# A change to a kernel

A Trainium2 kernel in raw Bass. Each change is traced through the code before it is run; then its result is given, and at the end why.

## The inputs

The reference program's inputs, by name, type and shape:

~~~text
x: float32 [50000, 256]
src: int32 [25000]
dst: int32 [25000]
edge_attr_3: float32 [25000, 3]
L0_gnn_W: float32 [8, 256, 256]
L0_gnn_att_src: float32 [8, 256]
L0_gnn_att_dst: float32 [8, 256]
L0_gnn_bias_gat: float32 [8, 256]
L0_gnn_gate_weights: float32 [8]
L0_gnn_ln_gamma: float32 [256]
L0_gnn_ln_beta: float32 [256]
L0_gnn_Wo: float32 [256, 256]
L0_gnn_bo: float32 [256]
L1_gnn_W1: float32 [3, 128]
L1_gnn_b1: float32 [128]
L1_gnn_W2: float32 [128, 1]
L1_gnn_b2: float32 [1]
L1_gnn_Wc: float32 [256, 256]
L1_gnn_bc: float32 [256]
~~~

## The kernel

This version passes the check below. Parts that the changes do not touch are left out, as marked.

~~~python
from contextlib import ExitStack
import numpy as np
import concourse.bass as bass
from concourse import mybir
FP32 = mybir.dt.float32
FP32R = mybir.dt.float32r
BF16 = mybir.dt.bfloat16
I32 = mybir.dt.int32
ALU = mybir.AluOpType
ACT = mybir.ActivationFunctionType
AX = mybir.AxisListType
P = 128
N = 50000
E = 25000
D = 256
A = D // P
H = 8
TB = 4
BLK = TB * P
EB = -(-E // BLK)
EP = EB * BLK
ET = EP // P
NB = 2 * -(-N // (2 * BLK))
NT = NB * TB
K = 14
C = EP // K
CT = C // P
SP_ROWS = H * K
RP = SP_ROWS + K
ROW = D + 4
# ... lines 31 to 34 left out
LAST_BASE = N - BLK
def pipeline(eng, units, unroll, depth, steps):
    most = max(lag for lag, _ in steps)
    head = unroll * (-(-(most + depth) // unroll))
    whole = units // unroll * unroll
    def peeled(turn):
        for lag, fn in steps:
            g = turn - lag
            if 0 <= g < units:
                fn(g, g % unroll, g // unroll)
    for turn in range(head):
        peeled(turn)
    with eng.Fori(head // unroll, whole // unroll) as j:
        for r in range(unroll):
            for lag, fn in steps:
                fn(j * unroll + (r - lag), (r - lag) % unroll, j + (r - lag) // unroll)
    for turn in range(whole, units + most):
        peeled(turn)
def wait_reuse(eng, sem, count):
    if not isinstance(count, int) or count > 0:
        eng.wait_ge(sem, count)
def hold(eng, sem, count, gate):
    if not isinstance(count, int):
        eng.wait_ge(sem, count)
        eng.sem_inc(gate, 1)
    elif count > 0:
        eng.wait_ge(sem, count)
def build(nc, x, edge_index_cols, edge_dst_cols, edge_next_cols, dst_runs, edge_attr_t,
          W, att_src, att_dst, bias_gat, gate_weights, gamma_cols, beta_cols, Wo, bo,
          W1, b1, W2, b2, Wc, bc, out, dbg=None):
    diff_t = nc.dram_tensor("diff_t", (EB, P, A * BLK), FP32).ap()
    scores = nc.dram_tensor("scores", (2 * H, EP), FP32).ap()
    edge_pre = nc.dram_tensor("edge_pre", (1, EP), FP32).ap()
    same_row = nc.dram_tensor("same_row", (K, C), BF16).ap()
    last_of = nc.dram_tensor("last_of", (N, 1), I32).ap()
    gat_tab = nc.dram_tensor("gat_tab", (EP, ROW), FP32).ap()
    x1_tab = nc.dram_tensor("x1_tab", (N, ROW), FP32).ap()
    gcn_tab = nc.dram_tensor("gcn_tab", (EP, ROW), FP32).ap()
    ctx = ExitStack()
    with ctx:
        def sb(name, shape, dt=FP32, stack=ctx):
            return stack.enter_context(nc.sbuf_tensor(name, shape, dt))
        used = []
        def sem(name):
            used.append(nc.alloc_semaphore(name))
            return used[-1]
        bank = [ctx.enter_context(nc.psum_tensor(f"bank{i}", [P, 512], FP32)) for i in range(8)]
        sp_gate = sem("sp_gate")
        pool_gate = sem("pool_gate")
        dve_gate = sem("dve_gate")
# ... lines 85 to 91 stand in the diff
        out_bias = sb("out_bias", [P, D])
        bc_parts = sb("bc_parts", [3, D], BF16)
# ... lines 94 to 126 left out
        SL = 4
# ... lines 128 to 142 left out
        with ExitStack() as ph:
# ... lines 144 to 176 left out
            with nc.Block() as block:
                @block.gpsimd
                def _(pool):
# ... lines 180 to 187 left out
                    def gather(b, s, q):
# ... lines 189 to 193 left out
                        for t in range(TB):
                            for rows, c in ((xs, t), (xd, TB + t)):
                                nc.gpsimd.indirect_dma_start(
                                    out=rows[:, s, t, :], out_offset=None, in_=x[:, :],
                                    in_offset=bass.IndirectOffsetOnAxis(ap=idx[:, s, c:c + 1], axis=0),
                                    bounds_check=N - 1, oob_is_err=False).then_inc(a_rows[s], 16)
# ... lines 200 to 202 left out
                def _(sp):
                    sp.dma_start(idx_cols[:, :, :], edge_index_cols.rearrange("p (b c) -> p b c", b=EB)).then_inc(s_idx, 16)
                    for to, of in v_loads:
                        sp.dma_start(to, of).then_inc(s_vload, 16)
                    for r in range(H + 1):
                        sp.dma_start(dseg[r * K:(r + 1) * K, :], dst_runs).then_inc(s_segload, 16)
                    def load_attr(b, s, q):
                        hold(sp, a_zps, b + 1 - SL, sp_gate)
                        sp.dma_start(attr[:, s, :], edge_attr_t[:, bass.ds(b * BLK, BLK)]).then_inc(a_attr[s], 16)
# ... lines 212 to 215 left out
                    def store_scores(b, s, q):
                        hold(sp, a_ssb, b + 1, sp_gate)
                        sp.dma_start(scores[:, bass.ds(b * BLK, BLK)], sc[:, s % 2, :]).then_inc(a_sout[s % 2], 16)
                        sp.dma_start(edge_pre[:, bass.ds(b * BLK, BLK)], pre[:, s % 2, :]).then_inc(a_sout[s % 2], 16)
# ... lines 220 to 224 left out
                def _(dve):
                    done = [0]
                    def link(ins):
                        done[0] += 1
                        ins.then_inc(s_prep, 1)
                        dve.wait_ge(s_prep, done[0])
                    def prepare():
# ... lines 232 to 244 left out
                        nc.vector.tensor_scalar(gsh[0:SP_ROWS, H:H + 1], gate_rows[0:SP_ROWS, :], gmax[0:SP_ROWS, 0:1], None,
                                                ALU.subtract).then_inc(s_gexp_in, 1)
# ... lines 247 to 266 left out
                    def evacuate(b, s, q):
# ... lines 268 to 271 left out
                        nc.vector.tensor_scalar(sc[:, s2, :], bank[5][0:2 * H, :], SLOPE, None, ALU.mult).then_inc(a_lrelu, 1)
# ... lines 273 to 315 left out
                def _(act):
                    for to, of in mlp_loads:
                        act.dma_start(to, of).then_inc(s_mlpload, 16)
# ... lines 319 to 321 left out
                    def evacuate(b, s, q):
# ... lines 323 to 326 left out
                        nc.scalar.activation(d_t[:, s, 1, :], bank[1][:, :], ACT.Copy).then_inc(a_dsb, 1)
                        act.wait_ge(a_xps, b + 1)
                        nc.scalar.activation(x_t[:, s, 0, :], bank[2][:, :], ACT.Copy)
                        nc.scalar.activation(x_t[:, s, 1, :], bank[3][:, :], ACT.Copy).then_inc(a_xsb, 1)
# ... lines 331 to 370 left out
        with s_ph as ph:
# ... lines 372 to 391 left out
            bet = sb("bet", [P, A], stack=ph)
            bet_bc = sb("bet_bc", [P, A, P], stack=ph)
# ... lines 394 to 399 stand in the diff
            none_yet = sb("none_yet", [80, N // 80], I32, stack=ph)
            dst_c = sb("dst_c", [P, ET], I32, stack=ph)
# ... lines 402 to 407 left out
            w_loads = [
                (bias_bc[:, :], bias_gat.rearrange("h d -> (h d)").partition_broadcast(P)),
# ... lines 410 to 412 left out
                (bo_row[:, :], bo.partition_broadcast(P)),
# ... lines 414 to 416 left out
            with nc.Block() as block:
                @block.sync
                def _(sp):
# ... lines 420 to 423 left out
                    for to, of in w_loads:
                        sp.dma_start(to, of).then_inc(s_wts, 16)
                    hold(sp, s_noedge, 1, sp_gate)
                    sp.dma_start(last_of.rearrange("(p c) o -> p (c o)", p=80), none_yet[:, :]).then_inc(s_nostore, 16)
                    hold(sp, s_same_in, 1, sp_gate)
                    sp.dma_start(same_row, same_bf[:, :]).then_inc(s_same_out, 16)
# ... lines 430 to 442 left out
                def _(pool):
                    done = [0]
                    def link(ins):
                        done[0] += 1
                        ins.then_inc(s_pool, 1)
                        pool.wait_ge(s_pool, done[0])
# ... lines 449 to 453 left out
                    for h in range(H):
# ... lines 455 to 457 left out
                        if h == 0:
                            link(nc.gpsimd.tensor_scalar(m1[:, :, :], wh, g, None, ALU.mult))
                            link(nc.gpsimd.tensor_scalar(bgat[:, :], bh, g, None, ALU.mult))
                        else:
                            link(nc.gpsimd.tensor_scalar(head_w[:, :, :], wh, g, None, ALU.mult))
                            link(nc.gpsimd.tensor_tensor(m1[:, :, :], m1[:, :, :], head_w[:, :, :], ALU.add))
                            link(nc.gpsimd.tensor_scalar(head_b[:, :], bh, g, None, ALU.mult))
                            link(nc.gpsimd.tensor_tensor(bgat[:, :], bgat[:, :], head_b[:, :], ALU.add))
# ... lines 466 to 471 stand in the diff
                        link(nc.gpsimd.tensor_scalar(bet_bc[:, a, :], ones[:, :], bet[:, a:a + 1], None, ALU.mult))
                    pool.sem_inc(s_wg, 1)
                    link(nc.gpsimd.tensor_copy(bc_16[:, 0, :], bc_one[:, :]))
                    link(nc.gpsimd.tensor_tensor(bc_rest[:, :], bc_one[:, :], bc_16[:, 0, :], ALU.subtract))
                    link(nc.gpsimd.tensor_copy(bc_16[:, 1, :], bc_rest[:, :]))
                    link(nc.gpsimd.tensor_tensor(bc_rest[:, :], bc_rest[:, :], bc_16[:, 1, :], ALU.subtract))
                    nc.gpsimd.tensor_copy(bc_16[:, 2, :], bc_rest[:, :]).then_inc(s_bc, 1)
                    pool.wait_ge(s_mean_sb, 1)
                    for a in range(A):
                        link(nc.gpsimd.tensor_tensor(cwo[:, a, :], wg[:, a, :], means[:, 0, :], ALU.subtract))
                    link(nc.gpsimd.tensor_tensor(out_bias[:, :], bo_row[:, :], means[:, 1, :], ALU.add))
                    pool.wait_ge(s_hi, 1)
                    link(nc.gpsimd.tensor_tensor(w_lo[:, :, :], w_sb[:, :, :], w_hi[:, :, :].bitcast(FP32), ALU.subtract))
                @block.scalar
                def _(act):
                    act.wait_ge(s_pen, 1)
                    nc.scalar.activation(pen_p[0:RP, :], same_p[0:RP, :], ACT.Identity, scale=HUGE, bias=huge_col[0:RP, 0:1]).then_inc(s_pen, 1)
                    nc.scalar.activation(pen_n[0:RP, :], same_n[0:RP, :], ACT.Identity, scale=HUGE, bias=huge_col[0:RP, 0:1]).then_inc(s_pen, 1)
                    nc.scalar.activation(same_bf[:, :], same_p[0:K, :], ACT.Copy).then_inc(s_same_in, 1)
                    act.wait_ge(s_pre_load, 16)
                    nc.scalar.activation(wpre[:, :], wpre[:, :], ACT.Exp, scale=-1.0).then_inc(s_wexp, 1)
                    nc.scalar.activation(w_hi[:, :, :], w_sb[:, :, :], ACT.Copy).then_inc(s_hi, 1)
# ... lines 494 to 508 left out
                def _(dve):
                    done = [0]
                    scans = [0]
                    def link(ins):
                        done[0] += 1
                        ins.then_inc(s_dve, 1)
                        dve.wait_ge(s_dve, done[0])
# ... lines 516 to 549 left out
                    nc.vector.tensor_tensor(run1[0:RP, :], s_edge[0:RP, :], run2[0:RP, :], ALU.subtract).then_inc(s_exp_in, 1)
                    nc.vector.tensor_tensor(work[0:RP, :], s_self[0:RP, :], run2[0:RP, :], ALU.subtract).then_inc(s_exp_in, 1)
# ... lines 552 to 559 left out
                    nc.vector.scalar_tensor_tensor(run1[0:RP, :], s_edge[0:RP, :], gate_rows[0:RP, 0:1], run2[0:RP, :],
                                                   ALU.mult, ALU.mult).then_inc(s_beta, 1)
                    for n, (j, m) in enumerate(GRP):
                        dve.wait_ge(s_cols, n + 1)
                        src = bank[2 + n % 2][:, :].rearrange("p (j r) -> p j r", r=P)
                        to = beta_cols_sb[:, :, :].rearrange("p h (k j) -> p j (h k)", j=CT)
                        nc.vector.tensor_copy(to[:, j:j + m, :], src[:, 0:m, 0:RP])
                        src = bank[4 + n % 2][:, :].rearrange("p (j r) -> p j r", r=P)
                        to = deg_inv[:, :].rearrange("p (k j) -> p j k", j=CT)
# ... lines 569 to 604 left out
                                                       ident[0:RP, 0:RP])
                        last.then_inc(s_cols, 1)
# ... lines 607 to 613 stand in the diff
        b_lo = sem("b_lo")
        b_u = sem("b_u")
# ... lines 616 to 623 left out
        b_pad = sem("b_pad")
        b_out = [sem(f"b_out{s}") for s in range(2)]
        b_idx = sem("b_idx")
# ... lines 627 to 632 stand in the diff
            acc = sb("acc", [P, 2, 2, D], stack=ph)
            gsum = sb("gsum_b", [P, 2, TB, D], stack=ph)
            pfx = sb("pfx", [P, 2, A, BLK], stack=ph)
            grow = sb("grow", [P, 2, TB, ROW], stack=ph)
            note = sb("note", [P, 2, 2 * TB], I32, stack=ph)
            with nc.Block() as block:
                @block.sync
                def _(sp):
                    def load(b, s, q):
                        hold(sp, b_lo, b - 1, sp_gate)
                        sp.dma_start(dt[:, s, :, :].rearrange("p a e -> p (a e)"),
                                     diff_t[bass.ds(b, 1), :, :].rearrange("o p c -> (o p) c")).then_inc(b_load[s], 16)
                        if isinstance(b, int) and b == 1:
                            sp.dma_start(mask[:, :], same_row.rearrange("k c -> (k c)").partition_broadcast(P)).then_inc(s_mask, 16)
                    def store(b, s, q):
                        hold(sp, b_rowsum, b + 1, sp_gate)
                        sp.dma_start(gat_tab[bass.ds(b * BLK, BLK), :].rearrange("(t p) c -> p t c", p=P),
                                     grow[:, s, :, :]).then_inc(b_out[s], 16)
                    pipeline(sp, EB, 2, 2, [(0, load), (4, store)])
                    hold(sp, b_out[0], 16 * ((EB + 1) // 2), sp_gate)
                    hold(sp, b_out[1], 16 * (EB // 2), sp_gate)
# ... lines 654 to 661 stand in the diff
                        nc.gpsimd.tensor_tensor(lo[:, s, :, :], dt[:, s, :, :], hi[:, s, :, :].bitcast(FP32), ALU.subtract
                                                ).then_inc(b_lo, 1)
                    def note_last(b, s, q):
                        hold(pool, b_noted[s], 16 * TB * q, pool_gate)
                        nc.gpsimd.tensor_copy(note[:, s, 0:TB], scatter_to[:, bass.ds(b * TB, TB)]).then_inc(b_idx, 1)
                        nc.gpsimd.tensor_copy(note[:, s, TB:2 * TB], edge_ids[:, bass.ds(b * TB, TB)]).then_inc(b_idx, 1)
                        hold(pool, b_idx, 2 * (b + 1), pool_gate)
                        for t in range(TB):
                            nc.gpsimd.indirect_dma_start(
                                out=last_of[:, :], out_offset=bass.IndirectOffsetOnAxis(ap=note[:, s, t:t + 1], axis=0),
                                in_=note[:, s, TB + t:TB + t + 1], in_offset=None,
                                bounds_check=N - 1, oob_is_err=False).then_inc(b_noted[s], 16)
                    def finish(b, s, q):
                        hold(pool, b_evac, b + 1, pool_gate)
                        nc.gpsimd.tensor_tensor(grow[:, s, :, 0:D], grow[:, s, :, 0:D],
                                                bgat[:, :].unsqueeze(1).to_broadcast([P, TB, D]), ALU.add)
                        nc.gpsimd.tensor_copy(grow[:, s, :, D:D + 1],
                                              dinv[:, bass.ds(b * TB, TB)].unsqueeze(2)).then_inc(b_rowsum, 1)
                    pipeline(pool, EB, 2, 2, [(0, split), (1, note_last), (4, finish)])
# ... lines 681 to 683 left out
                def _(act):
                    def split(b, s, q):
                        act.wait_ge(b_load[s], 16 * (q + 1))
                        wait_reuse(act, b_u, TB * NQ * (b - 1))
                        nc.scalar.activation(hi[:, s, :, :], dt[:, s, :, :], ACT.Copy).then_inc(b_hi, 1)
                    def init(b, s, q):
                        for t in range(TB):
                            act.wait_ge(b_u, TB * NQ * b + NQ * t + 1)
                            wait_reuse(act, b_sum, TB * b + t - 1)
                            for h in range(2):
                                last = nc.scalar.activation(acc[:, t % 2, h, :], bank[0][:, h * D:(h + 1) * D], ACT.Copy,
                                                            scale=beta_cols_sb[:, h, bass.ds(b * TB + t, 1)])
                            last.then_inc(b_init, 1)
                    def evacuate(b, s, q):
                        act.wait_ge(b_back, b + 1)
                        wait_reuse(act, b_out[s], 16 * q)
                        act.wait_ge(b_pad, 2)
# ... lines 701 to 706 left out
                def _(dve):
                    def accumulate(b, s, q):
                        for t in range(TB):
                            u = TB * b + t
                            for n in range(1, NQ):
# ... lines 712 to 715 left out
                                for h in range(2):
                                    if n > 1:
                                        dve.wait_ge(b_acc, 6 * u + 2 * n - 3 + h)
                                    nc.vector.scalar_tensor_tensor(
                                        acc[:, t % 2, h, :], bank[n][:, h * D:(h + 1) * D],
                                        beta_cols_sb[:, 2 * n + h, bass.ds(u, 1)], acc[:, t % 2, h, :],
                                        ALU.mult, ALU.add).then_inc(b_acc, 1)
# ... lines 723 to 736 left out
                    dve.wait_ge(b_pad, 2)
                    pipeline(dve, EB, 2, 2, [(1, accumulate), (2, scan)])
                @block.tensor
                def _(pe):
# ... lines 741 to 766 left out
                    def back(b, s, q):
                        pe.wait_ge(b_scan, b + 1)
                        wait_reuse(pe, b_evac, b)
                        for t in range(TB):
                            for a in range(A):
                                at = (t % 2) * D + a * P
                                last = nc.tensor.transpose(bank[6 + t // 2][:, at:at + P],
                                                           pfx[:, s, a, t * P:(t + 1) * P], ident[:, :])
                        last.then_inc(b_back, 1)
                    pipeline(pe, EB, 2, 2, [(1, products), (2, transpose), (3, back)])
        c_x = [sem(f"c_x{s}") for s in range(SL)]
        c_last = sem("c_last")
        c_last_rest = sem("c_last_rest")
        c_lidx = sem("c_lidx")
        c_fill = sem("c_fill")
        c_tmpl = sem("c_tmpl")
        c_rows = [sem(f"c_rows{s}") for s in range(SL)]
# ... lines 784 to 790 stand in the diff
        c_agg = sem("c_agg")
        c_rt = sem("c_rt")
# ... lines 793 to 796 left out
        c_y = sem("c_y")
# ... lines 798 to 801 left out
        c_shift = sem("c_shift")
        c_fin = sem("c_fin")
# ... lines 804 to 813 stand in the diff
            base = LAST_BASE if last else b * BLK
            return table[bass.ds(base, BLK), 0:width].rearrange("(p t) c -> p t c", p=P)
        def blocks(eng, depth, steps):
            most = max(lag for lag, _ in steps)
            head = SL * (-(-(most + depth) // SL))
            whole = NB // SL * SL
            assert whole < NB
            def peeled(turn):
                for lag, fn in steps:
                    g = turn - lag
                    if 0 <= g < NB:
                        fn(g, g % SL, g // SL, g == NB - 1)
# ... lines 826 to 830 left out
                        fn(j * SL + (r - lag), (r - lag) % SL, j + (r - lag) // SL, False)
            for turn in range(whole, NB + most):
# ... lines 833 to 843 stand in the diff
            xo = sb("xo", [P, SL, TB, ROW], stack=ph)
            st = sb("st", [P, 4, 6], stack=ph)
# ... lines 846 to 851 left out
            with nc.Block() as block:
                @block.sync
                def _(sp):
                    def load(b, s, q, last):
# ... lines 856 to 880 stand in the diff
                    hold(pool, c_tmpl, 4, pool_gate)
                    def gather(b, s, q, last):
                        hold(pool, c_fill, b + 1, pool_gate)
                        if isinstance(b, int):
                            pool.wait_ge(c_last, 16)
                            if b >= SL:
                                pool.wait_ge(c_last_rest, 32)
                        hold(pool, c_rows[s], 16 * TB * q, pool_gate)
                        nc.gpsimd.tensor_copy(lidx[:, s, :], last_sb[:, bass.ds(b, 1), :].rearrange("p o t -> p (o t)")
                                              ).then_inc(c_lidx, 1)
                        hold(pool, c_lidx, b + 1, pool_gate)
                        for t in range(TB):
                            nc.gpsimd.indirect_dma_start(
                                out=gin[:, s, t, :], out_offset=None, in_=gat_tab[:, :],
                                in_offset=bass.IndirectOffsetOnAxis(ap=lidx[:, s, t:t + 1], axis=0),
# ... lines 896 to 903 stand in the diff
                        hold(pool, c_out[s], 16 * q, pool_gate)
                        nc.gpsimd.tensor_copy(xo[:, s, :, D:D + 1], gin[:, s, :, D:D + 1]).then_inc(c_dinv, 1)
                    blocks(pool, SL, [(3, factor), (0, gather), (2, residual)])
                @block.tensor
                def _(pe):
# ... lines 909 to 925 stand in the diff
                        wait_reuse(pe, c_rt_sb, g - 1)
                        for a in range(A):
# ... lines 928 to 930 left out
                    def project(g, r, q):
                        pe.wait_ge(c_rt_sb, g + 1)
                        wait_reuse(pe, c_y, g - 1)
# ... lines 934 to 937 left out
                    pipeline(pe, NT, U, 2, [(0, x_transpose), (RES_LAG, residual), (RT_LAG, res_transpose), (OUT_LAG, project)])
                @block.scalar
                def _(act):
                    def refill(s):
                        nc.scalar.activation(gin[:, s, :, :], fill[:, :, :], ACT.Copy).then_inc(c_fill, 1)
# ... lines 943 to 948 left out
                    act.wait_ge(c_tmpl, 4)
                    for s in range(SL):
                        refill(s)
# ... lines 952 to 959 stand in the diff
                        nc.scalar.activation(rt[:, r % RT, :, :], bank[4 + r % 2][:, 0:D].rearrange("p (a e) -> p a e", a=A), ACT.Copy
                                             ).then_inc(c_rt_sb, 1)
# ... lines 962 to 971 left out
                    def finish(g, r, q):
# ... lines 973 to 976 left out
                        nc.scalar.activation(xo[:, s, t, 0:D], y[:, s, t, :], ACT.Identity, bias=shift[:, s, t:t + 1],
                                             scale=rstd2[:, s, t:t + 1]).then_inc(c_fin, 1)
                    pipeline(act, NT, U, U, [(0, x_evacuate), (RT_LAG, res_evacuate), (RT_LAG + 1, std), (OUT_LAG + 3, std2),
# ... lines 980 to 985 stand in the diff
                        if t == 0:
                            dve.wait_ge(c_rows[s], 16 * TB * (q + 1))
                        wait_reuse(dve, c_rt, g - 3)
                        nc.vector.tensor_tensor(res[:, r % 4, :], gin[:, s, t, 0:D], bank[2 + r % 2][:, 0:D], ALU.add
                                                ).then_inc(c_res_sb, 1)
                    def stats(g, r, q):
                        dve.wait_ge(c_res_sb, g + 1)
                        nc.vector.bn_stats(st[:, r % 4, :], res[:, r % 4, :]).then_inc(c_mv, 1)
                    def aggregate(g, r, q):
# ... lines 995 to 998 left out
                    def scale(g, r, q):
# ... lines 1000 to 1003 left out
                    def add_residual(g, r, q):
                        s, t = r // TB, r % TB
                        dve.wait_ge(c_o, g + 1)
                        if t == 0:
                            dve.wait_ge(c_rstd, SL * q + s + 1)
# ... lines 1009 to 1015 stand in the diff
                    def aggregate2(g, r, q):
# ... lines 1017 to 1020 left out
                    def scale2(g, r, q):
# ... lines 1022 to 1025 left out
                    def shifts2(g, r, q):
                        if r % TB == TB - 1:
                            s = r // TB
# ... lines 1029 to 1038 stand in the diff
        d_scaled = sem("d_scaled")
        d_t_ps = sem("d_t_ps")
        d_scan = sem("d_scan")
        d_back = sem("d_back")
        d_evac = sem("d_evac")
# ... lines 1044 to 1050 stand in the diff
            scaled = sb("scaled", [P, 2, TB, D], stack=ph)
            pfx = sb("pfx_d", [P, 2, A, BLK], stack=ph)
            trow = sb("trow", [P, 2, TB, ROW], stack=ph)
# ... lines 1054 to 1061 stand in the diff
                                              ).then_inc(d_idx, 1)
                        hold(pool, d_idx, b + 1, pool_gate)
                        for t in range(TB):
                            nc.gpsimd.indirect_dma_start(
                                out=xr[:, s, t, :], out_offset=None, in_=x1_tab[:, :],
                                in_offset=bass.IndirectOffsetOnAxis(ap=idx[:, s, t:t + 1], axis=0),
                                bounds_check=N - 1, oob_is_err=False).then_inc(d_rows[s], 16)
                    pipeline(pool, EB, SL, SL, [(0, gather)])
                @block.vector
                def _(dve):
                    def coefficient(b, s, q):
                        dve.wait_ge(d_rows[s], 16 * TB * (q + 1))
                        wait_reuse(dve, d_scaled, TB * (b - 1))
# ... lines 1075 to 1080 stand in the diff
                        for a in range(A):
                            last = nc.vector.tensor_tensor_scan(
                                pfx[:, s % 2, a, :], mask[:, bass.ds(b * BLK, BLK)], bank[a][:, :],
                                pfx[:, 1 - s % 2, a, BLK - 1:BLK], ALU.mult, ALU.add)
                        last.then_inc(d_scan, 1)
                    def factor(b, s, q):
# ... lines 1087 to 1092 stand in the diff
                def _(act):
                    def scale(b, s, q):
                        act.wait_ge(d_coef, b + 1)
                        wait_reuse(act, d_t_ps, b - 1)
                        for t in range(TB):
                            nc.scalar.activation(scaled[:, s % 2, t, :], xr[:, s, t, 0:D], ACT.Copy, scale=coef[:, s % 2, t:t + 1]
                                                 ).then_inc(d_scaled, 1)
# ... lines 1100 to 1106 stand in the diff
                        last.then_inc(d_evac, 1)
                    pipeline(act, EB, SL, SL, [(0, scale), (2, evacuate)])
                @block.tensor
                def _(pe):
# ... lines 1111 to 1118 left out
                    def back(b, s, q):
                        pe.wait_ge(d_scan, b + 1)
                        wait_reuse(pe, d_evac, b)
                        for t in range(TB):
                            for a in range(A):
                                at = (t % 2) * D + a * P
                                last = nc.tensor.transpose(bank[2 + t // 2][:, at:at + P],
                                                           pfx[:, s, a, t * P:(t + 1) * P], ident[:, :])
                        last.then_inc(d_back, 1)
# ... lines 1128 to 1139 stand in the diff
        e_lidx = sem("e_lidx")
        e_fill = sem("e_fill")
        e_tmpl = sem("e_tmpl")
# ... lines 1143 to 1155 left out
        with ExitStack() as ph:
            xin = sb("x1in", [P, SL, TB, D], stack=ph)
            lidx = sb("lidx_e", [P, SL, TB], I32, stack=ph)
            fill = sb("fill_e", [P, TB, ROW], stack=ph)
# ... lines 1160 to 1163 left out
            xo = sb("xo_e", [P, SL, TB, D], stack=ph)
# ... lines 1165 to 1168 left out
            with nc.Block() as block:
                @block.sync
                def _(sp):
                    def load(b, s, q, last):
                        hold(sp, e_y, TB * (b + 1 - SL), sp_gate)
                        sp.dma_start(xin[:, s, :, :], node_rows(x1_tab, b, D, last)).then_inc(e_x[s], 16)
                    def store(b, s, q, last):
                        hold(sp, e_fin, TB * (b + 1), sp_gate)
                        if last:
                            hold(sp, e_out[s - 1], 16 * (q + 1), sp_gate)
                        sp.dma_start(node_rows(out, b, D, last), xo[:, s, :, :]).then_inc(e_out[s], 16)
                    blocks(sp, SL, [(0, load), (OUT_BEHIND - 1, store)])
                    for s in range(SL):
                        hold(sp, e_out[s], 16 * len(range(s, NB, SL)), sp_gate)
                @block.gpsimd
                def _(pool):
# ... lines 1185 to 1191 stand in the diff
                        nc.gpsimd.tensor_copy(lidx[:, s, :], last_sb[:, bass.ds(b, 1), :].rearrange("p o t -> p (o t)")
                                              ).then_inc(e_lidx, 1)
                        hold(pool, e_lidx, b + 1, pool_gate)
                        for t in range(TB):
                            nc.gpsimd.indirect_dma_start(
                                out=gin[:, s, t, :], out_offset=None, in_=gcn_tab[:, :],
                                in_offset=bass.IndirectOffsetOnAxis(ap=lidx[:, s, t:t + 1], axis=0),
                                bounds_check=EP - 1, oob_is_err=False).then_inc(e_rows[s], 16)
# ... lines 1200 to 1218 left out
                def _(act):
                    def refill(s):
                        nc.scalar.activation(gin[:, s, :, :], fill[:, :, :], ACT.Copy).then_inc(e_fill, 1)
# ... lines 1222 to 1225 left out
                    act.wait_ge(e_tmpl, 2)
# ... lines 1227 to 1238 left out
                    def finish(g, r, q):
# ... lines 1240 to 1243 left out
                        nc.scalar.activation(xo[:, s, t, :], y[:, s, t, :], ACT.Identity, bias=shift[:, s, t:t + 1],
                                             scale=rstd[:, s, t:t + 1]).then_inc(e_fin, 1)
                    pipeline(act, NT, U, U, [(0, evacuate), (7, std), (1, refill_used), (13, finish)])
                @block.vector
                def _(dve):
                    def mix_rows(g, r, q):
# ... lines 1250 to 1254 left out
                        nc.vector.scalar_tensor_tensor(mix[:, r % 4, :], xin[:, s, t, :], gin[:, s, t, D:D + 1],
                                                       gin[:, s, t, 0:D], ALU.mult, ALU.add).then_inc(e_mix, 1)
                    def add_residual(g, r, q):
                        s, t = r // TB, r % TB
                        dve.wait_ge(e_o, g + 1)
                        if t == 0:
                            wait_reuse(dve, e_fin, g + TB - U)
                        nc.vector.tensor_tensor(y[:, s, t, :], xin[:, s, t, :], bank[2 + r % 4][:, 0:D], ALU.add).then_inc(e_y, 1)
                    def stats(g, r, q):
                        dve.wait_ge(e_y, g + 1)
                        nc.vector.bn_stats(st[:, r % 4, :], y[:, r // TB, r % TB, :]).then_inc(e_mv, 1)
                    def aggregate(g, r, q):
# ... lines 1267 to 1270 left out
                    def scale(g, r, q):
# ... lines 1272 to 1275 left out
                    def shifts(g, r, q):
                        if r % TB == TB - 1:
                            s = r // TB
                            dve.wait_ge(e_rstd, SL * q + s + 1)
                            nc.vector.scalar_tensor_tensor(shift[:, s, :], mv[:, s, :, 0], -1.0, rstd[:, s, :],
                                                           ALU.mult, ALU.mult).then_inc(e_shift, 1)
# ... lines 1282 to 1315 left out
~~~

## The check

Each version is built for the chip and then run in the instruction-level simulator with its race detector on. The run must end, and the outputs must be finite and agree with the reference within bounds. A version can fail by a data race, a semaphore race, a deadlock, NaN or inf, wrong values, a read of memory that it has not written, or a refusal by the build. The simulator fills memory that was never written with NaN and refuses most reads of bytes that still belong to an earlier tile.

## Change 1, to the kernel above

~~~diff
--- before.py
+++ after.py
@@ -85,7 +85,8 @@
         ident = sb("ident", [P, P])
         one = sb("one", [1, 1])
         eps_col = sb("eps_col", [P, 1])
-        m1 = sb("m1", [P, A, D])
+        m1_hi = sb("m1_hi", [P, A, D], FP32R)
+        m1_lo = sb("m1_lo", [P, A, D], FP32R)
         cwo = sb("cwo", [P, A, D])
         wc = sb("wc", [P, A, D])
         bgat = sb("bgat", [P, D])
@@ -394,6 +395,7 @@
             ones = sb("ones", [P, P], stack=ph)
             mean_m = sb("mean_m", [P, P], stack=ph)
             bo_row = sb("bo_row", [P, D], stack=ph)
+            m1 = sb("m1", [P, A, D], stack=ph)
             head_w = sb("head_w", [P, A, D], stack=ph)
             head_b = sb("head_b", [P, D], stack=ph)
             means = sb("means", [P, 2, D], stack=ph)
@@ -466,6 +468,8 @@
                     for a in range(A):
                         link(nc.gpsimd.tensor_tensor(m1[:, a, a * P:(a + 1) * P], m1[:, a, a * P:(a + 1) * P],
                                                      ident[:, :], ALU.add))
+                    link(nc.gpsimd.tensor_copy(m1_hi[:, :, :], m1[:, :, :]))
+                    link(nc.gpsimd.tensor_tensor(m1_lo[:, :, :], m1[:, :, :], m1_hi[:, :, :].bitcast(FP32), ALU.subtract))
                     pool.wait_ge(s_wot_sb, 1)
                     for a in range(A):
                         link(nc.gpsimd.tensor_scalar(wg[:, a, :], wot[:, a, :], gam[:, a:a + 1], None, ALU.mult))
@@ -607,7 +611,6 @@
         early.close()
         nc.clear_and_free_semaphores(used)
         nc.all_engine_barrier()
-        mask = sb("mask", [P, EP], BF16)
         s_mask = sem("s_mask")
         b_load = [sem(f"b_load{s}") for s in range(2)]
         b_hi = sem("b_hi")
@@ -627,6 +630,7 @@
         b_noted = [sem(f"b_noted{s}") for s in range(2)]
         NQ = H // 2
         with ExitStack() as ph:
+            mask = sb("mask", [P, EP], BF16, stack=ph)
             dt = sb("dt", [P, 2, A, BLK], stack=ph)
             hi = sb("hi", [P, 2, A, BLK], FP32R, stack=ph)
             lo = sb("lo", [P, 2, A, BLK], FP32R, stack=ph)
@@ -654,8 +658,8 @@
                     hold(sp, s_mask, 16, sp_gate)
                 @block.gpsimd
                 def _(pool):
-                    nc.gpsimd.memset(grow[:, :, :, :], 0.0).then_inc(b_pad, 1)
-                    nc.gpsimd.memset(pfx[:, :, :, :], 0.0).then_inc(b_pad, 1)
+                    nc.gpsimd.memset(grow[:, :, :, D:ROW], 0.0).then_inc(b_pad, 1)
+                    nc.gpsimd.memset(pfx[:, 1, :, BLK - 1:BLK], 0.0).then_inc(b_pad, 1)
                     def split(b, s, q):
                         hold(pool, b_hi, b + 1, pool_gate)
                         hold(pool, b_u, TB * NQ * (b - 1), pool_gate)
@@ -784,7 +788,8 @@
         c_xb = sem("c_xb")
         c_dinv = sem("c_dinv")
         c_xt = sem("c_xt")
-        c_xt_sb = sem("c_xt_sb")
+        c_xt_hi = sem("c_xt_hi")
+        c_xt_lo = sem("c_xt_lo")
         c_res = sem("c_res")
         c_res_sb = sem("c_res_sb")
         c_mv = sem("c_mv")
@@ -804,10 +809,10 @@
         c_out = [sem(f"c_out{s}") for s in range(SL)]
         U = SL * TB
         RT = 8
-        RES_LAG = 2
-        RT_LAG = 4
-        OUT_LAG = 10
-        FIN_LAG = 19
+        RES_LAG = 3
+        RT_LAG = 5
+        OUT_LAG = 11
+        FIN_LAG = 20
         OUT_BEHIND = 7
         last_sb = sb("last_sb", [P, NB, TB], I32)
         def node_rows(table, b, width, last):
@@ -833,11 +838,12 @@
                 peeled(turn)
         with ExitStack() as ph:
             xin = sb("xin", [P, SL, TB, D], stack=ph)
-            xb = sb("xb", [P, 2, TB, D], stack=ph)
+            xb = sb("xb", [P, SL, TB, D], stack=ph)
             lidx = sb("lidx", [P, SL, TB], I32, stack=ph)
             fill = sb("fill", [P, TB, ROW], stack=ph)
             gin = sb("gin", [P, SL, TB, ROW], stack=ph)
-            xt = sb("xt", [P, 4, A, P], stack=ph)
+            xt_hi = sb("xt_hi", [P, 4, A, P], FP32R, stack=ph)
+            xt_lo = sb("xt_lo", [P, 4, A, P], FP32R, stack=ph)
             res = sb("res", [P, 4, D], stack=ph)
             rt = sb("rt", [P, RT, A, P], stack=ph)
             y = sb("y", [P, SL, TB, D], stack=ph)
@@ -856,25 +862,25 @@
                         hold(sp, c_xb, b + 1 - SL, sp_gate)
                         hold(sp, c_xt, TB * (b + 1 - SL), sp_gate)
                         sp.dma_start(xin[:, s, :, :], node_rows(x, b, D, last)).then_inc(c_x[s], 16)
+                        if isinstance(b, int) and b == 0:
+                            for b0, b1, done in ((0, SL, c_last), (SL, NB - 1, c_last_rest)):
+                                sp.dma_start(last_sb[:, b0:b1, :], last_of[b0 * BLK:b1 * BLK, :]
+                                             .rearrange("(b p t) o -> p b (t o)", p=P, t=TB)).then_inc(done, 16)
+                            sp.dma_start(last_sb[:, NB - 1, :], last_of[LAST_BASE:N, :].rearrange("(p t) o -> p (t o)", p=P)
+                                         ).then_inc(c_last_rest, 16)
                     def store(b, s, q, last):
                         hold(sp, c_fin, TB * (b + 1), sp_gate)
                         hold(sp, c_dinv, b + 1, sp_gate)
                         if last:
                             hold(sp, c_out[s - 1], 16 * (q + 1), sp_gate)
                         sp.dma_start(node_rows(x1_tab, b, ROW, last), xo[:, s, :, :]).then_inc(c_out[s], 16)
-                    for b0, b1 in ((0, SL), (SL, NB - 1)):
-                        sp.dma_start(last_sb[:, b0:b1, :], last_of[b0 * BLK:b1 * BLK, :]
-                                     .rearrange("(b p t) o -> p b (t o)", p=P, t=TB)
-                                     ).then_inc(c_last if b0 == 0 else c_last_rest, 16)
-                    sp.dma_start(last_sb[:, NB - 1, :], last_of[LAST_BASE:N, :].rearrange("(p t) o -> p (t o)", p=P)
-                                 ).then_inc(c_last_rest, 16)
                     blocks(sp, SL, [(0, load), (OUT_BEHIND, store)])
                     for s in range(SL):
                         hold(sp, c_out[s], 16 * len(range(s, NB, SL)), sp_gate)
                 @block.gpsimd
                 def _(pool):
-                    nc.gpsimd.memset(xo[:, :, :, :], 0.0).then_inc(c_tmpl, 1)
-                    nc.gpsimd.memset(fill[:, :, :], 0.0).then_inc(c_tmpl, 1)
+                    nc.gpsimd.memset(xo[:, :, :, D:ROW], 0.0).then_inc(c_tmpl, 1)
+                    nc.gpsimd.memset(fill[:, :, D:ROW], 0.0).then_inc(c_tmpl, 1)
                     hold(pool, c_tmpl, 2, pool_gate)
                     nc.gpsimd.memset(fill[:, :, D:D + 1], 1.0).then_inc(c_tmpl, 1)
                     nc.gpsimd.tensor_copy(fill[:, :, 0:D], bgat[:, :].unsqueeze(1).to_broadcast([P, TB, D])).then_inc(c_tmpl, 1)
@@ -896,8 +902,8 @@
                                 bounds_check=EP - 1, oob_is_err=False).then_inc(c_rows[s], 16)
                     def residual(b, s, q, last):
                         hold(pool, c_x[s], 16 * (q + 1), pool_gate)
-                        hold(pool, c_y, TB * (b - 1), pool_gate)
-                        nc.gpsimd.tensor_tensor(xb[:, s % 2, :, :], xin[:, s, :, :],
+                        hold(pool, c_y, TB * (b + 1 - SL), pool_gate)
+                        nc.gpsimd.tensor_tensor(xb[:, s, :, :], xin[:, s, :, :],
                                                 out_bias[:, :].unsqueeze(1).to_broadcast([P, TB, D]), ALU.add).then_inc(c_xb, 1)
                     def factor(b, s, q, last):
                         hold(pool, c_rows[s], 16 * TB * (q + 1), pool_gate)
@@ -909,17 +915,20 @@
                     def x_transpose(g, r, q):
                         if r % TB == 0:
                             pe.wait_ge(c_x[r // TB], 16 * (q + 1))
-                        wait_reuse(pe, c_xt_sb, g - 1)
+                        wait_reuse(pe, c_xt_lo, g - 1)
                         for a in range(A):
                             last = nc.tensor.transpose(bank[r % 2][:, a * P:(a + 1) * P],
                                                        xin[:, r // TB, r % TB, a * P:(a + 1) * P], ident[:, :])
                         last.then_inc(c_xt, 1)
                     def residual(g, r, q):
-                        pe.wait_ge(c_xt_sb, g + 1)
+                        pe.wait_ge(c_xt_hi, g + 1)
+                        pe.wait_ge(c_xt_lo, g + 1)
                         wait_reuse(pe, c_res_sb, g - 1)
                         for a in range(A):
-                            last = nc.tensor.matmul(bank[2 + r % 2][:, 0:D], xt[:, r % 4, a, :], m1[:, a, :],
-                                                    start=a == 0, stop=a == A - 1)
+                            to = bank[2 + r % 2][:, 0:D]
+                            nc.tensor.matmul(to, xt_hi[:, r % 4, a, :], m1_hi[:, a, :], start=a == 0, stop=False)
+                            nc.tensor.matmul(to, xt_hi[:, r % 4, a, :], m1_lo[:, a, :], start=False, stop=False)
+                            last = nc.tensor.matmul(to, xt_lo[:, r % 4, a, :], m1_hi[:, a, :], start=False, stop=a == A - 1)
                         last.then_inc(c_res, 1)
                     def res_transpose(g, r, q):
                         pe.wait_ge(c_res_sb, g + 1)
@@ -952,8 +961,8 @@
                     def x_evacuate(g, r, q):
                         act.wait_ge(c_xt, g + 1)
                         wait_reuse(act, c_res, g - 3)
-                        nc.scalar.activation(xt[:, r % 4, :, :], bank[r % 2][:, 0:D].rearrange("p (a e) -> p a e", a=A), ACT.Copy
-                                             ).then_inc(c_xt_sb, 1)
+                        nc.scalar.activation(xt_hi[:, r % 4, :, :], bank[r % 2][:, 0:D].rearrange("p (a e) -> p a e", a=A),
+                                             ACT.Copy).then_inc(c_xt_hi, 1)
                     def res_evacuate(g, r, q):
                         act.wait_ge(c_rt, g + 1)
                         wait_reuse(act, c_o, g + 1 - RT)
@@ -980,6 +989,10 @@
                                              (RT_LAG + 3, refill_used), (FIN_LAG, finish)])
                 @block.vector
                 def _(dve):
+                    def x_low(g, r, q):
+                        dve.wait_ge(c_xt_hi, g + 1)
+                        nc.vector.tensor_tensor(xt_lo[:, r % 4, :, :], bank[r % 2][:, 0:D].rearrange("p (a e) -> p a e", a=A),
+                                                xt_hi[:, r % 4, :, :].bitcast(FP32), ALU.subtract).then_inc(c_xt_lo, 1)
                     def add_rows(g, r, q):
                         s, t = r // TB, r % TB
                         dve.wait_ge(c_res, g + 1)
@@ -1009,7 +1022,7 @@
                             dve.wait_ge(c_xb, SL * q + s + 1)
                             wait_reuse(dve, c_fin, g + TB - U)
                         nc.vector.scalar_tensor_tensor(y[:, s, t, :], bank[6 + r % 2][:, 0:D], rstd[:, s, t:t + 1],
-                                                       xb[:, s % 2, t, :], ALU.mult, ALU.add).then_inc(c_y, 1)
+                                                       xb[:, s, t, :], ALU.mult, ALU.add).then_inc(c_y, 1)
                     def stats2(g, r, q):
                         dve.wait_ge(c_y, g + 1)
                         nc.vector.bn_stats(st2[:, r % 4, :], y[:, r // TB, r % TB, :]).then_inc(c_mv2, 1)
@@ -1029,10 +1042,10 @@
                             dve.wait_ge(c_rstd2, SL * q + s + 1)
                             nc.vector.scalar_tensor_tensor(shift[:, s, :], mv2[:, s, :, 0], -1.0, rstd2[:, s, :],
                                                            ALU.mult, ALU.mult).then_inc(c_shift, 1)
-                    y_lag = OUT_LAG - RES_LAG
-                    pipeline(dve, NT, U, U, [(0, add_rows), (y_lag, add_residual), (1, stats), (y_lag + 1, stats2),
-                                             (2, aggregate), (y_lag + 2, aggregate2), (4, scale), (y_lag + 4, scale2),
-                                             (y_lag + 5, shifts2)])
+                    pipeline(dve, NT, U, U, [(1, x_low), (RES_LAG, add_rows), (OUT_LAG, add_residual),
+                                             (RES_LAG + 1, stats), (OUT_LAG + 1, stats2),
+                                             (RES_LAG + 2, aggregate), (OUT_LAG + 2, aggregate2),
+                                             (RES_LAG + 4, scale), (OUT_LAG + 4, scale2), (OUT_LAG + 5, shifts2)])
         d_idx = sem("d_idx")
         d_rows = [sem(f"d_rows{s}") for s in range(SL)]
         d_coef = sem("d_coef")
@@ -1044,7 +1057,10 @@
         d_fac = sem("d_fac")
         d_pad = sem("d_pad")
         d_out = [sem(f"d_out{s}") for s in range(2)]
+        d_mask = sem("d_mask")
+        d_mask_rest = sem("d_mask_rest")
         with ExitStack() as ph:
+            mask = sb("mask_d", [P, EP], BF16, stack=ph)
             idx = sb("idx_d", [P, SL, TB], I32, stack=ph)
             xr = sb("xr", [P, SL, TB, ROW], stack=ph)
             coef = sb("coef", [P, 2, TB], stack=ph)
@@ -1054,8 +1070,6 @@
             with nc.Block() as block:
                 @block.gpsimd
                 def _(pool):
-                    nc.gpsimd.memset(trow[:, :, :, :], 0.0).then_inc(d_pad, 1)
-                    nc.gpsimd.memset(pfx[:, :, :, :], 0.0).then_inc(d_pad, 1)
                     def gather(b, s, q):
                         hold(pool, d_scaled, TB * (b + 1 - SL), pool_gate)
                         nc.gpsimd.tensor_copy(idx[:, s, :], idx_cols[:, bass.ds(b, 1), 0:TB].rearrange("p o c -> p (o c)")
@@ -1075,6 +1089,8 @@
                         nc.vector.tensor_tensor(coef[:, s % 2, :], beta_cols_sb[:, H, bass.ds(b * TB, TB)], xr[:, s, :, D], ALU.mult
                                                 ).then_inc(d_coef, 1)
                     def scan(b, s, q):
+                        if isinstance(b, int):
+                            dve.wait_ge(d_mask if b < SL else d_mask_rest, 16)
                         dve.wait_ge(d_t_ps, b + 1)
                         wait_reuse(dve, d_back, b - 1)
                         wait_reuse(dve, d_scan, b)
@@ -1087,6 +1103,8 @@
                         wait_reuse(dve, d_out[s % 2], 16 * (2 * q + s // 2))
                         nc.vector.tensor_copy(trow[:, s % 2, :, D:D + 1], deg_inv[:, bass.ds(b * TB, TB)].unsqueeze(2)
                                               ).then_inc(d_fac, 1)
+                    nc.vector.memset(trow[:, :, :, D:ROW], 0.0).then_inc(d_pad, 1)
+                    nc.vector.memset(pfx[:, 1, :, BLK - 1:BLK], 0.0).then_inc(d_pad, 1)
                     dve.wait_ge(d_pad, 2)
                     pipeline(dve, EB, SL, SL, [(0, coefficient), (1, scan), (2, factor)])
                 @block.scalar
@@ -1100,7 +1118,6 @@
                     def evacuate(b, s, q):
                         act.wait_ge(d_back, b + 1)
                         wait_reuse(act, d_out[s % 2], 16 * (2 * q + s // 2))
-                        act.wait_ge(d_pad, 1)
                         for half in range(2):
                             last = nc.scalar.activation(trow[:, s % 2, 2 * half:2 * half + 2, 0:D],
                                                         bank[2 + half][:, :].rearrange("p (t d) -> p t d", d=D), ACT.Copy)
@@ -1128,12 +1145,17 @@
                     pipeline(pe, EB, 2, 2, [(0, transpose), (1, back)])
                 @block.sync
                 def _(sp):
+                    edges = same_row.rearrange("k c -> (k c)")
+                    for e0, e1, done in ((0, SL * BLK, d_mask), (SL * BLK, EP, d_mask_rest)):
+                        sp.dma_start(mask[:, e0:e1], edges[e0:e1].partition_broadcast(P)).then_inc(done, 16)
                     def store(b, s, q):
                         hold(sp, d_evac, b + 1, sp_gate)
                         hold(sp, d_fac, b + 1, sp_gate)
                         sp.dma_start(gcn_tab[bass.ds(b * BLK, BLK), :].rearrange("(t p) c -> p t c", p=P),
                                      trow[:, s, :, :]).then_inc(d_out[s], 16)
                     pipeline(sp, EB, 2, 2, [(0, store)])
+                    hold(sp, d_mask, 16, sp_gate)
+                    hold(sp, d_mask_rest, 16, sp_gate)
                     hold(sp, d_out[0], 16 * ((EB + 1) // 2), sp_gate)
                     hold(sp, d_out[1], 16 * (EB // 2), sp_gate)
         e_x = [sem(f"e_x{s}") for s in range(SL)]
@@ -1185,7 +1207,6 @@
                     nc.gpsimd.memset(fill[:, :, :], 0.0).then_inc(e_tmpl, 1)
                     hold(pool, e_tmpl, 1, pool_gate)
                     nc.gpsimd.memset(fill[:, :, D:D + 1], 1.0).then_inc(e_tmpl, 1)
-                    hold(pool, e_tmpl, 2, pool_gate)
                     def gather(b, s, q, last):
                         hold(pool, e_fill, b + 1, pool_gate)
                         hold(pool, e_rows[s], 16 * TB * q, pool_gate)
~~~

### Trace

1. The diff, in order.
- `m1` leaves the outer stack; `m1_hi`, `m1_lo` (FP32R, 2048 B per partition each) enter it. `m1` is reallocated in the second phase.
- Two Pool `link` instructions fill `m1_hi` and `m1_lo`.
- `mask` (50,176 B) moves into the phase-b stack. The memsets of `grow` and `pfx` shrink.
- Phase c: `c_xt_sb` becomes `c_xt_hi`/`c_xt_lo`; lags RES 3, RT 5, OUT 11, FIN 20; `xb` goes to SL slots; `xt` splits.
- `last_sb` loads move behind `load(0)`; `xo` and `fill` memsets shrink; `residual` on Pool has a new wait.
- PE issues three FP32R matmuls per half; the vector engine gains `x_low`; its lags are rewritten.
- Phase d: `mask_d`, `d_mask`, `d_mask_rest`; memsets move to the vector engine; the scalar wait on `d_pad` goes.
- Phase e: one Pool hold on `e_tmpl` goes.

2. `m1_hi` and `m1_lo`. The copy is linked after the identity add, and the subtraction is linked after the copy. Their reader is phase c, in a later Block. All operands are SBUF, so Pool may touch them. `w_lo` already has the same form on Pool: fp32 inputs, one bitcast from FP32R. `done[0]` counts the extra links, and the next hand-over to others, `pool.sem_inc(s_wg, 1)`, is unaffected in value. Any absolute wait on `s_pool` elsewhere would be in unprinted lines. The only printed reader of the old `m1` was the PE residual, now rewritten.

3. Space. The second phase grows 4096 B and phase b 2048 B. Phase c gains 2048 + 8192 (`xb`) + 4096 (`xt`) B and loses 50,176 B. Phase d swaps one mask for another. The second-phase total cannot be formed from printed lines, but its growth is small.

4. Phase b. `mask` is loaded at b == 1. Head is 2*ceil((4+2)/2) = 6, so b == 1 is an integer turn and the load is issued. Are all `grow` bytes written before `store`? Columns 0:D come from `evacuate` and D:ROW from the memset, ordered through `b_pad` 2, then `b_evac`, then `finish`. For `pfx`, the seed of block 0 is slot 1, column BLK-1, if the scan matches phase d's printed form; that body is left out. `back` reads slot s only after `b_scan`.

5. Is PSUM bank r%2 safe with two readers? Transpose g=0 writes bank 0 and raises `c_xt` to 1. Scalar reads bank 0 and raises `c_xt_hi` to 1; `x_low(0)` waits `c_xt_hi` 1 and then reads bank 0. The two readers never overlap. Transpose g=2 rewrites bank 0 after `wait_reuse(pe, c_xt_lo, 1)`, so both reads are over. `x_low(0)` beside `x_evacuate(1)` uses bank 0 against bank 1. This satisfies the Trainium skill's PSUM page, which forbids two engines on one bank and quadrant at once.

6. Slots of `xt_hi` and `xt_lo` (four). For g=4, scalar waits `c_res` ≥ 1. PE's residual 0 had waited both `c_xt_hi` 1 and `c_xt_lo` 1, so `x_low(0)` has read `xt_hi` slot 0. `x_low(4)` writes `xt_lo` slot 0 after `c_xt_hi` 5, which carries that same `c_res`. Both reuses are ordered. `x_low` has one PSUM input and one SBUF input with SBUF output, which is legal.

7. Matmul group: a=0 hi·hi has start True, the next four False, and the last, a=1 lo·hi, stops and is counted. Nothing else opens a group in bank 2+r%2 meanwhile; its reuse waits `c_res_sb` g-1. Both operands of each matmul are FP32R. Dropping lo·lo leaves only a second-order error.

8. Does the new chain deadlock? At turn T, PE does transpose(T), residual(T-3), res_transpose(T-5), project(T-11). Vector does `x_low(T-1)`, add_rows(T-3), add_residual(T-11), stats(T-4), scale(T-7), scale2(T-15), shifts2(T-16). Transpose(g+2) needs `x_low(g)`, which needs vector turn g finished. That turn wants residual(g-3) and project(g-11), both PE turn g, earlier than PE turn g+2. It wants std(g-7) and std2(g-15) in scalar turn g-1, which need aggregate(g-7) and aggregate2(g-15) from vector turn g-2. Every edge points backwards.
`finish(g)` at t=0 needs shifts of tile g+3, vector turn g+19, before scalar turn g+20. `add_residual(g)` needs the block's scale at turn g+10, before g+11.

9. Loop edges. Vector: most = 16, head 32 and whole 384 of NT = 392, tail to turn 407. Scalar: most 20, head 48. PE: 13 rounds to 16. All heads lie below 384, so each g occurs once.

10. `xb` with four slots: Pool writes block b after `c_y` ≥ 4(b-3), meaning block b-4 was consumed; b=4 waits 4. Block b is wanted at vector turn 4b+11. Pool turn b+2 follows `factor(b-1)`, which waits the store of block b-5, whose finish is scalar turn 4b+3. Gather(b+2) needs the refill after block b-2, also scalar turn 4b+3. Both precede 4b+11, so no cycle.

11. `last_sb`: the block guarded by `b == 0` runs in the peeled first turn, as load(0) has no positive wait. Gather waits `c_last` 16, and from b=4 `c_last_rest` 32, the sum of both DMAs. The Pool head covers turns 0 to 7, so b=4 is an integer and takes the wait. Rows 2048:49664 and 49488:50000 are in bounds.

12. `xo` and `fill`: the store needs `c_fin` for 0:D and `c_dinv` after `hold(pool, c_tmpl, 4, ...)` for D:ROW. `fill` 0:D is written by the copy and scalar refills only after `c_tmpl` 4. No byte stays unwritten.

13. Phase d mask: blocks 0 to 3 use columns 0:2048 after `d_mask` 16. Blocks 4 and on come after `d_mask_rest` 16; head 4*ceil(6/4) = 8 makes scan(4) an integer turn. Each semaphore has one DMA, so 16 means landed, as the Trainium skill's DMA page states. K*C = 14*1792 = 25088 = EP, a full cover.

14. Does scalar's lost `d_pad` wait race? It writes `trow` 0:D; the memset writes D:ROW, different bytes. Store waits `d_fac`, raised behind `dve.wait_ge(d_pad, 2)`, so the padding is complete. Block 0's scan reads `pfx` slot 1 column BLK-1, also after that wait. Both writers moved with both increments, so the count of 2 is met.

15. Phase e: scalar keeps `act.wait_ge(e_tmpl, 2)` before `refill`, and Pool's first gather holds `e_fill` 1, which follows it. The removed hold was redundant.

16. No fault found. The riskiest new access is `x_low` as second reader of bank r%2, closed by `dve.wait_ge(c_xt_hi, g + 1)` and `wait_reuse(pe, c_xt_lo, g - 1)`. What remains is second-phase space and unprinted lines. The forecast is a pass.

Verdict before the run: it passes the check (chance of passing: 88 in 100).

### Result

The version passed the check.

## Why change 1 passed

A near version failed with a semaphore race:

~~~text
SemaphoreRace: DVE (I-8319) waits for semaphore $176 d_mask >= 16, which can be met by SP (I-8877) (incremented it to 16) and also by SP (I-8878) (incremented it to 32): on hardware the wait may pass after either.
~~~

From that version to this one:

~~~diff
--- before.py
+++ after.py
@@ -1059,4 +1059,5 @@
         d_out = [sem(f"d_out{s}") for s in range(2)]
         d_mask = sem("d_mask")
+        d_mask_rest = sem("d_mask_rest")
         with ExitStack() as ph:
             mask = sb("mask_d", [P, EP], BF16, stack=ph)
@@ -1090,5 +1091,5 @@
                     def scan(b, s, q):
                         if isinstance(b, int):
-                            dve.wait_ge(d_mask, 16 if b < SL else 32)
+                            dve.wait_ge(d_mask if b < SL else d_mask_rest, 16)
                         dve.wait_ge(d_t_ps, b + 1)
                         wait_reuse(dve, d_back, b - 1)
@@ -1146,6 +1147,6 @@
                 def _(sp):
                     edges = same_row.rearrange("k c -> (k c)")
-                    for e0, e1 in ((0, SL * BLK), (SL * BLK, EP)):
-                        sp.dma_start(mask[:, e0:e1], edges[e0:e1].partition_broadcast(P)).then_inc(d_mask, 16)
+                    for e0, e1, done in ((0, SL * BLK, d_mask), (SL * BLK, EP, d_mask_rest)):
+                        sp.dma_start(mask[:, e0:e1], edges[e0:e1].partition_broadcast(P)).then_inc(done, 16)
                     def store(b, s, q):
                         hold(sp, d_evac, b + 1, sp_gate)
@@ -1154,5 +1155,6 @@
                                      trow[:, s, :, :]).then_inc(d_out[s], 16)
                     pipeline(sp, EB, 2, 2, [(0, store)])
-                    hold(sp, d_mask, 32, sp_gate)
+                    hold(sp, d_mask, 16, sp_gate)
+                    hold(sp, d_mask_rest, 16, sp_gate)
                     hold(sp, d_out[0], 16 * ((EB + 1) // 2), sp_gate)
                     hold(sp, d_out[1], 16 * (EB // 2), sp_gate)
~~~

The most fragile place is the split mask load of phase d. SP issues both DMAs back to back, while `scan` may start blocks 0 to 3 once only the first 2048 columns have landed.

In the near version both DMAs incremented `d_mask`, and the vector engine waited `16 if b < SL else 32`. The message says its wait for 16 can be met by SP I-8877, which brings the semaphore to 16, and also by I-8878, which brings it to 32. The ids match the two loop trips; which trip each one is, is likely from issue order.

The rule comes from the message, and the Trainium skill's page on DMA agrees. A DMA's 16 is a sum of increments from engines that finish separately, so two DMAs in flight on one semaphore can fill the count before the first has landed.

Here `dve.wait_ge(d_mask if b < SL else d_mask_rest, 16)` and `.then_inc(done, 16)` give each DMA its own semaphore. Each 16 is then that DMA's full count. The two closing SP holds now ask 16 of each. `c_last_rest` may still be shared by two DMAs, because it is only waited for at their sum, 32.

On a chip. No chip run of this version is shown, and a pass in the simulator leaves that open.

The trace in hindsight. The forecast was right, and step 13 decided it: "Each semaphore has one DMA, so 16 means landed" is exactly what the near version lacks. Step 11 rightly treats 32 on `c_last_rest` as the sum of two DMAs.

Step 2 has a false sentence: "The only printed reader of the old `m1` was the PE residual"; the Pool adds over the heads and the `ident` add also read `m1`. These stay in the phase that now owns it, so nothing breaks.

Step 3 could not form the second-phase total, and steps 4, 8 and 10 lean on left-out bodies such as the phase b scan, `std` and `refill_used`. The pass settles for this check the doubts about space and unprinted lines.

To carry over. When one load is split so that a consumer can start on the first part, check that no wait asks for less than the sum of all DMAs on its semaphore whose increments are ordered neither after the wait nor after the increments that it counts. A wait for one part alone needs a semaphore that only that DMA increments, or every increment that the wait does not count ordered after that wait or after that DMA's increments.
